# A change to a kernel

A Trainium2 kernel in raw Bass. Each change is traced through the code before it is run; then its result is given, and at the end why.

## The inputs

From the reference program:

~~~python
kernel_name = 'mk_adaln_d1_jaxref_r8_c0910b'
_drawn_inputs = setup_inputs
def setup_inputs(seed: int=0):
    np.random.seed(seed)
    _w = jnp.asarray
    def _L0_attn_setup():
        import jax, jax.numpy as jnp
        import numpy as np
        NUM_HEADS = 16
        BASE = 10000.0
        def _rope(t, cos_t, sin_t):
            k_max = t.shape[-1] // 2
            tr = t.reshape(*t.shape[:-1], k_max, 2)
            x0, x1 = (tr[..., 0], tr[..., 1])
            out = jnp.stack([cos_t * x0 - sin_t * x1, sin_t * x0 + cos_t * x1], axis=-1)
            return out.reshape(t.shape)
        key = jax.random.key(seed)
        ks = jax.random.split(key, 5)
        b, n, c = (4, 512, 128)
        return {'x': jax.random.normal(ks[0], (b, n, c), jnp.float32), 'W_qk': jax.random.normal(ks[1], (2 * c, c), jnp.float32) * 0.02, 'b_qk': jax.random.normal(ks[2], (2 * c,), jnp.float32) * 0.02, 'lepe_w': jax.random.normal(ks[3], (c, 1, 3), jnp.float32) * 0.1, 'lepe_b': jax.random.normal(ks[4], (c,), jnp.float32) * 0.02}
    _L0_attn_in = _L0_attn_setup()
    def _L0_ffn_setup():
        import jax, jax.numpy as jnp
        import numpy as np
        B, N, DIM = (2, 256, 128)
        HEADS, DIM_HEAD, EXPERTS = (8, 64, 8)
        SCALE = DIM_HEAD ** (-0.5)
        key = jax.random.key(seed)
        ks = jax.random.split(key, 6)
        dim_inner = HEADS * DIM_HEAD
        return {'x': jax.random.normal(ks[0], (B, N, DIM), jnp.float32), 'w_q': jax.random.normal(ks[1], (DIM, dim_inner), jnp.float32) * 0.02, 'w_k': jax.random.normal(ks[2], (DIM, dim_inner), jnp.float32) * 0.02, 'w_gate': jax.random.normal(ks[3], (DIM, HEADS * EXPERTS), jnp.float32) * 0.02, 'value_experts': jax.random.normal(ks[4], (EXPERTS, HEADS, DIM, DIM_HEAD), jnp.float32) * 0.02, 'output_experts': jax.random.normal(ks[5], (EXPERTS, HEADS, DIM_HEAD, DIM), jnp.float32) * 0.02}
    _L0_ffn_in = _L0_ffn_setup()
    _L0_c = _w((lambda *s: np.random.randn(*s).astype(np.float32) * 0.05)(4, 128))
    _L0_wmod = _w((lambda *s: np.random.randn(*s).astype(np.float32) * 0.05)(128, 6 * 128) * 128 ** (-0.5))
    _d = {'L0_attn_x': _L0_attn_in['x'], 'L0_attn_W_qk': _L0_attn_in['W_qk'], 'L0_attn_b_qk': _L0_attn_in['b_qk'], 'L0_attn_lepe_w': _L0_attn_in['lepe_w'], 'L0_attn_lepe_b': _L0_attn_in['lepe_b'], 'L0_ffn_w_q': _L0_ffn_in['w_q'], 'L0_ffn_w_k': _L0_ffn_in['w_k'], 'L0_ffn_w_gate': _L0_ffn_in['w_gate'], 'L0_ffn_value_experts': _L0_ffn_in['value_experts'], 'L0_ffn_output_experts': _L0_ffn_in['output_experts'], 'L0_c': _L0_c, 'L0_wmod': _L0_wmod}
    _x0 = _d['L0_attn_x']
    _d['L0_attn_x'] = jax.random.normal(jax.random.fold_in(jax.random.key(seed), 1), (4, 1024, 128), dtype=_x0.dtype)
    del _x0
    return _d
def setup_inputs(seed=0):
    import zlib
    import numpy as np
    out = dict(_drawn_inputs(seed))
    spreads = {}
    factors = {'L0_attn_W_qk': 8.0,
     'L0_attn_b_qk': 24.395,
     'L0_attn_lepe_b': 8.0,
     'L0_ffn_w_q': 8.0,
     'L0_ffn_w_k': 8.0,
     'L0_ffn_w_gate': 8.0,
     'L0_ffn_value_experts': 8.0,
     'L0_ffn_output_experts': 8.0}
    for name, (base, spread) in spreads.items():
        noise = np.random.default_rng([zlib.crc32(name.encode()), seed]).standard_normal(out[name].shape)
        drawn = base * np.exp(spread * noise) if base else spread * noise
        out[name] = jnp.asarray(drawn.astype(out[name].dtype))
    for name, factor in factors.items():
        out[name] = (out[name] * factor).astype(out[name].dtype)
    return out
~~~

## The kernel

This version passes the check below. Parts that the changes do not touch are left out, as marked.

~~~python
from contextlib import ExitStack
import numpy as np
import concourse.bass as bass
from concourse import mybir
B, N, C = 4, 1024, 128
T = N // 128
LH = 16
LD = C // LH
H, K, E = 8, 64, 8
HP = H // 2
EC = E * K // 128
SCALE = float(K) ** -0.5
# ... lines 13 to 15 left out
MOD_SA, MOD_CA, MOD_GA, MOD_SB, MOD_CB, MOD_GB = range(6)
CONSTS = {"ident": C, "rot": C, "rot_t": C, "same_head": C, "head_of": LH, "rank": E, "expert_of": EC,
# ... lines 18 to 22 left out
HEAD_ORDER = [(what, n) for what, ns in (
    ("max", (0, 1)), ("values", (0, 1)), ("score", (0,)), ("values", (2,)), ("score", (1,)),
    ("max", (2, 3)), ("score", (2,)), ("values", (3,)), ("score", (3,)),
# ... lines 26 to 34 stand in the diff
    ctx = ExitStack()
    with ctx:
        def sb(name, shape, dt=f32):
            return ctx.enter_context(nc.sbuf_tensor(name, shape, dt))
        per_batch = {}
        def sem(name, per=0):
            made = ctx.enter_context(nc.semaphore(name))
            per_batch[id(made)] = per
            return made
        def own(h):
            return slice(K * (h % 2), K * (h % 2) + K)
        def other(h):
            return own(h + 1)
        def tiles(ap, w=C):
            return ap.rearrange("p (t c) -> p t c", c=w)
        small_loaded = sem("small_loaded")
        proj_loaded = sem("proj_loaded")
# ... lines 52 to 58 left out
        var_ready = sem("var_ready", 2)
        rstd_ready = sem("rstd_ready", 2)
        xn_ready = sem("xn_ready", 2 * T)
        xnT_ps = sem("xnT_ps", 2)
        hT_ready = sem("hT_ready", 1)
        h2T_ready = sem("h2T_ready", 1)
# ... lines 65 to 83 left out
        att_ps = sem("att_ps", 1)
        den_ps = sem("den_ps", 1)
        den_ready = sem("den_ready", 1)
# ... lines 87 to 92 stand in the diff
        gate_ready = sem("gate_ready", 1)
        mask_ready = sem("mask_ready", 1)
        proj_ps = sem("proj_ps", 2 * HP)
        proj_ready = sem("proj_ready", 2 * HP)
        val_ps = sem("val_ps", T * E)
        val_first = sem("val_first", T)
        val_picked = sem("val_picked", T * (E - 1))
        val_ready = sem("val_ready", T)
        max_ps = sem("max_ps", T * H)
        max_ready = sem("max_ready", T * H)
        maxrow_ps = sem("maxrow_ps", H)
        maxrow_ready = sem("maxrow_ready", H)
        maxrow_in = sem("maxrow_in", 16 * H)
        q_hi_ready = sem("q_hi_ready", H)
        k_hi_ready = sem("k_hi_ready", H)
# ... lines 108 to 110 left out
        k_lo_ready = sem("k_lo_ready", H)
        score_ps = sem("score_ps", T * H)
        prob_ready = sem("prob_ready", T * H)
        av_ps = sem("av_ps", 2 * H)
        o_ready = sem("o_ready", 2 * H)
        gb_ready = sem("gb_ready", 1)
        selT_ps = sem("selT_ps", 1)
        selT_ready = sem("selT_ready", 1)
        oT_ps = sem("oT_ps", HP)
# ... lines 120 to 125 left out
        out_ready = sem("out_ready", 1)
        out_stored = sem("out_stored", 16)
        dve_step = sem("dve_step", DVE_STEPS)
# ... lines 129 to 136 left out
        ident = const("ident")
# ... lines 138 to 141 left out
        wq_sb, wk_sb = sb("wq_sb", [C, H * K]), sb("wk_sb", [C, H * K])
        wg_sb = sb("wg_sb", [C, H * E])
        v_w = sb("v_w", [C, E, H * K])
# ... lines 145 to 153 left out
        x_sb, x1_sb = sb("x_sb", [128, T, C]), sb("x1_sb", [128, T, C])
        modb, gb_sb = sb("modb", [C, 6]), sb("gb_sb", [C, 1])
        stats, mv, ve = sb("stats", [128, T, 6]), sb("mv", [128, T, 2]), sb("ve", [128, T])
        rstd = sb("rstd", [128, T])
        p_sb = sb("p_sb", [128, 2, P_AT[T]])
        spare = p_sb[:, :, :].rearrange("p a n -> p (a n)")
        xn, att, x1_next = (tiles(spare[:, i * N:(i + 1) * N]) for i in range(3))
# ... lines 161 to 169 stand in the diff
        yT, out_sb = v_flat[:, 2 * N:3 * N], tiles(v_flat[:, 3 * N:4 * N])
        o_sb = sb("o_sb", [128, T, H, K])
        qk = sb("qk", [128, 2, HP, N])
        q_hl, k_hh = sb("q_hl", [128, 3, N], f32r), sb("k_hh", [128, 3, N], f32r)
        q_hm, k_l1 = sb("q_hm", [128, 2, N], f32r), sb("k_l1", [128, 2, N], f32r)
        spread_all = qk[:, :, :, :].rearrange("p a h n -> p (a h) n")
# ... lines 176 to 184 left out
        top, best, sel = sb("top", [128, T * H]), sb("best", [128, T * H]), sb("sel", [128, T * H])
        gate = sb("gate", [128, T * H])
        m8, mrow = sb("m8", [128, 2, T]), sb("mrow", [T, 2, 128], f32r)
        rden = sb("rden", [128, 2, 4])
# ... lines 189 to 194 stand in the diff
                self.eng, self.held, self.start = eng, None, {}
                self.ahead = 0
                self.target = eng.alloc_register(f"{eng.engine.name}_target")
# ... lines 198 to 200 left out
            def __call__(self, sem, count):
                per = per_batch[id(sem)]
                count += any(sem is s for s in one_ahead.values()) + self.ahead * per
# ... lines 204 to 213 left out
        def _(sp):
# ... lines 215 to 221 left out
            for dst, src in small:
                sp.dma_start(dst, src).then_inc(small_loaded, 16)
            for dst, src in ((wq_sb[:], w_q), (wk_sb[:], w_k), (v_w[:], v_exp), (o_w[:], o_exp)):
                sp.dma_start(dst, src).then_inc(proj_loaded, 16)
            upto = Counts(sp)
            sp.wait_ge(x1_ready, upto(x1_ready, 1))
            sp.dma_start(x_sb[:], x_v[1, :, :, :]).then_inc(x_loaded, 16)
            def batch(b, load_next):
                for h in range(H):
                    sp.wait_ge(maxrow_ready, upto(maxrow_ready, h + 1))
                    sp.dma_start(q_hm[other(h).start:other(h).start + 1, h % 2, :].bitcast(f32),
                                 mrow[:, h % 2, :].bitcast(f32)).then_inc(maxrow_in, 16)
                if load_next:
                    sp.wait_ge(x1_ready, upto(x1_ready, 2))
                    sp.dma_start(x_sb[:], x_v[b + 2, :, :, :]).then_inc(x_loaded, 16)
                sp.wait_ge(out_ready, upto(out_ready, 1))
                sp.dma_start(out_v[b, :, :, :], out_sb[:]).then_inc(out_stored, 16)
# ... lines 239 to 243 left out
            sp.wait_ge(out_stored, 16 * B + 1)
        @block.gpsimd
        def _(pool):
            upto = Counts(pool)
            def deviations():
# ... lines 249 to 277 stand in the diff
        @block.scalar
        def _(act):
            act.wait_ge(small_loaded, 16 * SMALL_LOADS)
            nc.scalar.activation(sig_sb[:], cT_sb[:], ACT.Exp, scale=-1.0).then_inc(silu_exp_ready, 1)
            act.wait_ge(setup_ready, 1)
            upto = Counts(act)
# ... lines 284 to 290 stand in the diff
                nc.scalar.activation(conv[:], hT[:, 1:N + 1], ACT.Identity,
                                                      scale=lw_sb[:, 1:2], bias=lb_sb[:]).then_inc(conv_mid, 1)
            def exp_keys():
                act.wait_ge(kmin_ready, upto(kmin_ready, 1))
                nc.scalar.activation(ke, ke, ACT.Exp).then_inc(kexp_ready, 1)
            def exp_queries():
                act.wait_ge(qmin_ready, upto(qmin_ready, 1))
                nc.scalar.activation(qe, qe, ACT.Exp).then_inc(qexp_ready, 1)
            def modulated_2():
                act.wait_ge(xnT_ps, upto(xnT_ps, 2))
                nc.scalar.activation(h2T[:], bank(6, 2), ACT.Identity,
                                                       scale=modb[:, MOD_CB:MOD_CB + 1],
                                                       bias=modb[:, MOD_SB:MOD_SB + 1]).then_inc(h2T_ready, 1)
            def double(h):
                act.wait_ge(oT_ps, upto(oT_ps, h // 2 + 1))
                if h >= 4:
                    act.wait_ge(z_ready, upto(z_ready, EC * (h - 3)))
                src = bank(2, 2)[K * (h % 2):K * (h % 2 + 1)]
# ... lines 309 to 323 stand in the diff
                        if h >= 3:
                            act.wait_ge(score_ps, upto(score_ps, T * (h - 2)))
                        nc.scalar.activation(q_hl[own(h), h % 3, :], q, ACT.Copy).then_inc(q_hi_ready, 1)
                    elif step == 1:
# ... lines 328 to 337 stand in the diff
                    for n, j in enumerate(KEY_ORDER):
                        act.wait_ge(score_ps, upto(score_ps, T * h + n + 1))
                        src = bank(3, 2)[:, 128 * j:N] if j < 4 else bank(5)[:, 128 * (j - 4):512]
                        nc.scalar.activation(p_sb[:, h % 2, P_AT[j]:P_AT[j + 1]], src, ACT.Exp,
# ... lines 342 to 349 stand in the diff
                        what[0](what[1])
                    elif not last:
                        upto.ahead = 1
                        what()
                        upto.ahead = 0
                act.wait_ge(z_used, upto(z_used, H * EC))
                act.wait_ge(gb_ready, upto(gb_ready, 1))
                nc.scalar.activation(yT, bank(0, 2), ACT.Copy, scale=gb_sb[:]).then_inc(yT_ready, 1)
# ... lines 358 to 366 left out
        def _(dve):
            v = nc.vector
            steps = [0]
            for ahead in one_ahead.values():
                dve.sem_inc(ahead, 1)
# ... lines 372 to 378 left out
            v.memset(k_l1[:].bitcast(f32), 0.0).then_inc(dve_step, 1)
# ... lines 380 to 413 left out
            def link(ins):
                links[0] += 1
                ins.then_inc(dve_step, 1)
                dve.wait_ge(dve_step, upto(dve_step, base + links[0] - upto.ahead * DVE_STEPS))
# ... lines 418 to 426 left out
            def normalised(src, k):
                dve.wait_ge(rstd_ready, upto(rstd_ready, k + 1))
                for t in range(T):
                    v.tensor_scalar(xn[:, t, :], src[:, t, :], mv[:, t, 0:1], rstd[:, t:t + 1],
                                                     ALU.subtract, ALU.mult).then_inc(xn_ready, 1)
            def first_norm(nb):
                link(v.tensor_copy(modb[:], mod_sb[:, :, bass.ds(nb, 1)].rearrange("p m b -> p (m b)")))
                dve.sem_inc(mod_picked, 1)
                dve.wait_ge(x_loaded, upto(x_loaded, 16))
                variances(x_sb)
            def first_norm_2():
                normalised(x_sb, 0)
# ... lines 439 to 479 left out
            def residual(nb):
                dve.wait_ge(conv_ps, upto(conv_ps, 1))
                link(v.tensor_tensor(att[:], att[:], tiles(bank(6, 2)), ALU.add))
                link(v.tensor_tensor(att[:], att[:], ga_row[:, bass.ds(nb, 1), :].broadcast_to([128, T, C]), ALU.mult))
                v.tensor_tensor(x1_next[:], att[:], x_sb[:], ALU.add).then_inc(x1_ready, 1)
                dve.wait_ge(x1_ready, upto(x1_ready, 1))
                variances(x1_next)
            def second_norm():
                normalised(x1_next, 1)
            def batch(b, last):
                dve.wait_ge(logit_ps, upto(logit_ps, 1))
                link(v.tensor_scalar(lg[:], tiles(bank(2), E), SATURATED, None, ALU.min))
                v.tensor_reduce(top[:], lg[:], AX.X, ALU.max).then_inc(top_ready, 1)
                dve.wait_ge(top_ready, upto(top_ready, 1))
                link(v.tensor_tensor(eq[:], lg[:], top[:].unsqueeze(2).broadcast_to([128, T * H, E]), ALU.is_equal))
                link(v.tensor_tensor(eq[:], eq[:], const("rank").unsqueeze(1).broadcast_to([128, T * H, E]), ALU.mult))
                link(v.tensor_reduce(best[:], eq[:], AX.X, ALU.max))
                v.tensor_scalar(sel[:], best[:], -1.0, float(E), ALU.mult, ALU.add)
                link(v.tensor_tensor(mask[:], eq[:], best[:].unsqueeze(2).broadcast_to([128, T * H, E]), ALU.is_equal))
# ... lines 499 to 525 stand in the diff
                    v.tensor_tensor(q_hl[other(h), h % 3, :], qk[own(h), 0, h // 2, :],
                                    q_hl[own(h), h % 3, :].bitcast(f32), ALU.subtract).then_inc(q_lo_ready, 1)
                def upper_queries(h):
# ... lines 529 to 534 stand in the diff
                    link(v.reciprocal(rden[:, half, :], src[:, :, K]))
                    g = gate[:].rearrange("p (t h) -> p t h", h=H)[:, 4 * half:4 * half + 4, h]
# ... lines 537 to 552 stand in the diff
                        maxima(h + 1, (6, 7))
                        max_row(h + 1)
                    if h + 2 < H:
# ... lines 556 to 567 stand in the diff
                        dve.wait_ge(oT_ready, upto(oT_ready, h + 1))
                        dve.wait_ge(selB_ps, upto(selB_ps, h + 1))
                    if n >= 4:
# ... lines 571 to 586 stand in the diff
            first_norm_2()
            h_natural()
            keys_min()
            keys()
            queries_min()
            queries()
            keys_values()
            rotated()
            convolved()
            rotated_back()
# ... lines 597 to 604 stand in the diff
            links[0] = 0
            batch(B - 1, True)
        @block.tensor
        def _(pe):
            mm = nc.tensor.matmul
            pe.wait_ge(silu_ready, 1)
            for m in range(6):
                mm(bank(0)[:, m * B:(m + 1) * B], wmod_view(m), silu_sb[:], start=True, stop=True)
            for i in range(B):
                last = mm(bank(1)[:, i * C:(i + 1) * C], silu_sb[:, i:i + 1].broadcast_to([C, 128]), wmod_view(MOD_GA),
                          start=True, stop=True)
            last.then_inc(mod_ps_ready, 1)
            pe.wait_ge(setup_ready, 1)
            upto = Counts(pe)
            def transpose_tiles(first, src, signal, width=128, waits=None):
                for t in range(T):
                    if waits:
                        waits(t)
# ... lines 623 to 629 stand in the diff
                transpose_tiles(6, lambda t: hT[:, 1 + t * 128:1 + (t + 1) * 128], hn_ps)
            def keys():
                pe.wait_ge(hn_ready, upto(hn_ready, 1))
                for i in range(2):
                    mm(bank(6 + i), ones_sb[:], bk_sb[:].unsqueeze(1).broadcast_to([1, 4, C]), start=True, stop=True)
                    for t in range(4):
                        n = 4 * i + t
                        last = mm(bank(6 + i)[:, t * C:(t + 1) * C], hT[:, 1 + n * 128:1 + (n + 1) * 128],
                                  wqk_sb[:, C:2 * C], start=False, stop=True, skip_group_check=True)
                last.then_inc(k_ps, 1)
            def queries():
                pe.wait_ge(k_ready, upto(k_ready, 1))
                for i in range(2):
                    last = mm(bank(6 + i), wqk_sb[:, 0:C], hT[:, 1 + i * 512:1 + (i + 1) * 512], start=True, stop=True)
                last.then_inc(q_ps, 1)
            def keys_values():
                pe.wait_ge(qT_ready, upto(qT_ready, 1))
                for t in range(T):
                    last = mm(bank(6)[:, 0:C + 1], kn[:, t * C:(t + 1) * C], hn[:, t, :], start=t == 0, stop=t == T - 1)
                last.then_inc(kv_ps, 1)
            def rotated():
                pe.wait_ge(kv_ready, upto(kv_ready, 1))
                mm(bank(7)[:, 0:C], const("rot_t"), kv_sb[:], start=True, stop=True).then_inc(rkv_ps, 1)
            def rotated_back():
                pe.wait_ge(rkv_ready, upto(rkv_ready, 1))
                pe.wait_ge(kmean_ready, upto(kmean_ready, 1))
                mm(bank(6)[:, 0:C], const("rot"), rkv_sb[:], start=True, stop=True).then_inc(rrkv_ps, 1)
                for t in range(T):
                    last = mm(bank(7)[:, t * LH:(t + 1) * LH], qT[:, t * 128:(t + 1) * 128], kvz[:, C:C + LH],
                              start=True, stop=True)
                last.then_inc(den_ps, 1)
            def attended():
                pe.wait_ge(rrkv_ready, upto(rrkv_ready, 1))
                pe.wait_ge(den_ready, upto(den_ready, 1))
                for t in range(T):
                    last = mm(bank(6, 2)[:, t * C:(t + 1) * C], qT[:, t * 128:(t + 1) * 128], kvz[:, 0:C],
                              start=True, stop=True)
                last.then_inc(att_ps, 1)
            def conv_turned():
                pe.wait_ge(conv_ready, upto(conv_ready, 1))
                pe.wait_ge(att_ready, upto(att_ready, 1))
                transpose_tiles(6, lambda t: conv[:, t * 128:(t + 1) * 128], conv_ps)
# ... lines 672 to 704 stand in the diff
                        pe.wait_ge(max_ready, upto(max_ready, T * h + n - 1))
# ... lines 706 to 712 stand in the diff
                    q = q_hl[:, h % 3, t * 128:(t + 1) * 128]
                    w = 128 * (t + 1)
                    for at in range(0, w, 512):
                        to = min(at + 512, w)
                        mm(dst[:, at:to], q, k_hh[:, h % 3, at:to], start=True, stop=True)
                    mm(dst[:, w - 128:w], ident_b[:], causal_b[:], start=False, stop=True,
# ... lines 719 to 725 stand in the diff
                        pe.wait_ge(prob_ready, upto(prob_ready, T * h + n - 1))
                    else:
                        if h:
                            pe.wait_ge(prob_ready, upto(prob_ready, T * h))
                        pe.wait_ge(maxrow_in, upto(maxrow_in, 16 * (h + 1)))
                    dst, off = (bank(3, 2), 0) if j < 4 else (bank(5), 512)
                    if n == 0:
                        pe.wait_ge(q_hm_ready, upto(q_hm_ready, h + 1))
                        pe.wait_ge(k_lo_ready, upto(k_lo_ready, h + 1))
                    edge = max(512, 128 * (j + 1)) if j < 4 else N
                    spans = [(at, to) for at, to in ((128 * j, edge), (edge, N)) if at < to]
                    for k, q, start in ((k_hh[:, h % 3], q_hl[:, h % 3], True), (k_l1[:, h % 2], q_hm[:, h % 2], False)):
                        for at, to in spans:
                            last = mm(dst[:, at - off:to - off], k[:, j * 128:(j + 1) * 128], q[:, at:to], start=start,
# ... lines 740 to 743 left out
                def av_tile(h, i):
                    need = 1 + max(KEY_ORDER.index(j) for j in range(i + 1))
                    pe.wait_ge(prob_ready, upto(prob_ready, T * h + need))
                    half = i // 4
                    if i % 4 == 0 and h:
                        pe.wait_ge(o_ready, upto(o_ready, 2 * (h - 1) + half + 1))
                    for j in range(i + 1):
                        at = P_AT[j] + 128 * (i - j)
                        last = mm(bank(6 + half)[:, (i % 4) * (K + 1):(i % 4 + 1) * (K + 1)],
# ... lines 753 to 768 stand in the diff
                        if what == "row" and h + 1 < H:
                            max_row(h + 1)
                        if what == "score" and h < H:
# ... lines 772 to 783 stand in the diff
                        pe.wait_ge(z_ready, upto(z_ready, EC * h))
                    for i in range(2):
# ... lines 786 to 816 stand in the diff
def constants():
    p = np.arange(128)
# ... lines 819 to 823 left out
    parts = {
        "ident": np.eye(128),
# ... lines 826 to 858 left out
~~~

## The check

Each version is built for the chip and then run in the instruction-level simulator with its race detector on. The run must end, and the outputs must be finite and agree with the reference within bounds. A version can fail by a data race, a semaphore race, a deadlock, NaN or inf, wrong values, a read of memory that it has not written, or a refusal by the build. The simulator fills memory that was never written with NaN and refuses most reads of bytes that still belong to an earlier tile.

## Change 1, to the kernel above

~~~diff
--- before.py
+++ after.py
@@ -26,9 +26,10 @@
     ("max", (4, 5)), ("values", (4,)), ("score", (4, 5)),
     ("max", (6, 7)), ("values", (5,)), ("score", (6, 7)), ("row", (0,)), ("values", (6, 7)),
 ) for n in ns]
+VALUES_MAX = [(t, e) for t in (5, 6) for e in (1, 3, 5, 7)]
 P_AT = [128 * (T * j - j * (j - 1) // 2) for j in range(T + 1)]
 SMALL_LOADS = 10
-DVE_STEPS = 49
+DVE_STEPS = 48
 def adaln_block(nc, x, w_qk_t, b_q, b_k, lepe_w, lepe_b, w_q, w_k, w_gate, v_exp, o_exp, c_t, w_mod, consts, out):
     f32, bf16, u32, f32r = mybir.dt.float32, mybir.dt.bfloat16, mybir.dt.uint32, mybir.dt.float32r
     ALU, ACT, AX = mybir.AluOpType, mybir.ActivationFunctionType, mybir.AxisListType
@@ -87,6 +88,7 @@
         att_ready = sem("att_ready", 1)
         conv_ps = sem("conv_ps", 1)
         x1_ready = sem("x1_ready", 1)
+        x1_kept = sem("x1_kept", 1)
         logit_ps = sem("logit_ps", 1)
         top_ready = sem("top_ready", 1)
         topexp_ready = sem("topexp_ready", 1)
@@ -161,9 +163,9 @@
         conv, ke, qe, qT, kn = (spare[:, i * N:(i + 1) * N] for i in range(3, 8))
         lg, eq, mask = (spare[:, 4 * N + i * N // 2:4 * N + (i + 1) * N // 2].rearrange("p (t e) -> p t e", e=E)
                         for i in range(3))
-        selT = spare[0:H, 8 * N:8 * N + N // 2].bitcast(bf16)
         hT = sb("hT", [C, N + 2])
         h2T = sb("h2T", [C, N])
+        selT = h2T[0:H, 0:N // 2].bitcast(bf16)
         v_sb = sb("v_sb", [128, T, H, K + 1])
         v_flat = v_sb[:, :, :, :].rearrange("p t h k -> p (t h k)")
         hn = v_flat[:, 0:T * (C + 1)].rearrange("p (t c) -> p t c", c=C + 1)
@@ -189,6 +191,8 @@
         PS = ctx.enter_context(nc.psum_tensor("PS", [128, 8 * 512], f32))
         def bank(i, n=1):
             return PS[:, i * 512:(i + n) * 512]
+        def max_slot(h, t):
+            return bank(4 if h == 0 else 1, 2) if t >= 4 else bank(6 if h == 0 else 0)
         block = ctx.enter_context(nc.Block())
         class Counts:
             def __init__(self, eng, first=0):
@@ -249,29 +253,43 @@
                 for k in range(2):
                     pool.wait_ge(var_ready, upto(var_ready, k + 1))
                     nc.gpsimd.tensor_tensor(rstd[:], ve[:], half_sb[:], ALU.pow).then_inc(rstd_ready, 1)
+            def lower_keys(h):
+                if h >= 2:
+                    pool.wait_ge(k_lo_ready, upto(k_lo_ready, h))
+                    pool.wait_ge(score_ps, upto(score_ps, T * (h - 1)))
+                else:
+                    pool.wait_ge(val_ready, upto(val_ready, T if h else 6))
+                pool.wait_ge(k_hi_ready, upto(k_hi_ready, h + 1))
+                nc.gpsimd.tensor_tensor(k_l1[own(h), h % 2, :], qk[own(h), 1, h // 2, :],
+                                        k_hh[own(h), h % 3, :].bitcast(f32), ALU.subtract).then_inc(k_lo_ready, 1)
+            def keep_x1():
+                pool.wait_ge(x1_ready, upto(x1_ready, 1))
+                pool.sem_inc(wait_carried, 1)
+                nc.gpsimd.tensor_copy(x1_sb[:], x1_next).then_inc(x1_kept, 1)
             def batch(last):
                 pool.wait_ge(gate_ready, upto(gate_ready, 1))
                 for t in range(T):
+                    if t == 6:
+                        lower_keys(0)
+                        pool.wait_ge(k_lo_ready, upto(k_lo_ready, 1))
                     pool.wait_ge(val_picked, upto(val_picked, (E - 1) * (t + 1)))
                     v_t = v_sb[:, t, :, 0:K]
                     g_t = gate[:, t * H:(t + 1) * H].unsqueeze(2).broadcast_to([128, H, K])
                     nc.gpsimd.tensor_tensor(v_t, v_t, g_t, ALU.mult).then_inc(val_ready, 1)
-                for h in range(H):
-                    if h:
-                        pool.wait_ge(k_lo_ready, upto(k_lo_ready, h))
-                    else:
-                        pool.wait_ge(val_ready, upto(val_ready, T))
-                    pool.wait_ge(k_hi_ready, upto(k_hi_ready, h + 1))
-                    if h >= 2:
-                        pool.wait_ge(score_ps, upto(score_ps, T * (h - 1)))
-                    nc.gpsimd.tensor_tensor(k_l1[own(h), h % 2, :], qk[own(h), 1, h // 2, :],
-                                            k_hh[own(h), h % 3, :].bitcast(f32), ALU.subtract).then_inc(k_lo_ready, 1)
+                for h in range(1, H):
+                    lower_keys(h)
                 if not last:
+                    pool.wait_ge(k_lo_ready, upto(k_lo_ready, H))
                     upto.ahead = 1
                     deviations()
                     upto.ahead = 0
+                    pool.wait_ge(out_ready, upto(out_ready, 1))
+                    upto.ahead = 1
+                    keep_x1()
+                    upto.ahead = 0
                 upto.next_batch()
             deviations()
+            keep_x1()
             with pool.Fori(0, B - 1):
                 batch(False)
             batch(True)
@@ -284,7 +302,7 @@
             def modulated():
                 act.wait_ge(xnT_ps, upto(xnT_ps, 1))
                 act.wait_ge(mod_picked, upto(mod_picked, 1))
-                nc.scalar.activation(hT[:, 1:N + 1], bank(6, 2), ACT.Identity,
+                nc.scalar.activation(hT[:, 1:N + 1], bank(0, 2), ACT.Identity,
                                                       scale=modb[:, MOD_CA:MOD_CA + 1],
                                                       bias=modb[:, MOD_SA:MOD_SA + 1]).then_inc(hT_ready, 1)
                 act.wait_ge(hT_ready, upto(hT_ready, 1))
@@ -309,15 +327,6 @@
                 nc.scalar.activation(oT[0:K, h % 4, :], src, ACT.Copy)
                 nc.scalar.activation(oT[K:2 * K, h % 4, :], src, ACT.Copy).then_inc(oT_ready, 1)
             def batch(last):
-                act.wait_ge(top_ready, upto(top_ready, 1))
-                nc.scalar.activation(gate[:], top[:], ACT.Exp, scale=-1.0).then_inc(topexp_ready, 1)
-                act.wait_ge(out_stored, upto(out_stored, 0))
-                for t in range(T):
-                    act.wait_ge(proj_ps, upto(proj_ps, t + 1))
-                    nc.scalar.activation(qk[:, t % 2, t // 2, :], bank(4 + 2 * (t % 2), 2),
-                                         ACT.Copy).then_inc(proj_ready, 1)
-                    act.wait_ge(val_ps, upto(val_ps, E * t + 1))
-                    nc.scalar.activation(v_sb[:, t, :, 0:K], tiles(bank(E * t % 4), K), ACT.Copy).then_inc(val_first, 1)
                 def upper_parts(h, step):
                     q, k = qk[own(h), 0, h // 2, :], qk[own(h), 1, h // 2, :]
                     if step == 0:
@@ -328,10 +337,28 @@
                         nc.scalar.activation(k_hh[own(h), h % 3, :], k, ACT.Copy).then_inc(k_hi_ready, 1)
                     else:
                         nc.scalar.activation(k_hh[other(h), h % 3, :], k, ACT.Copy).then_inc(k_hh_ready, 1)
+                def projected(t):
+                    act.wait_ge(proj_ps, upto(proj_ps, t + 1))
+                    nc.scalar.activation(qk[:, t % 2, t // 2, :], bank(4 + 2 * (t % 2), 2),
+                                         ACT.Copy).then_inc(proj_ready, 1)
+                projected(0)
+                projected(1)
+                act.wait_ge(top_ready, upto(top_ready, 1))
+                nc.scalar.activation(gate[:], top[:], ACT.Exp, scale=-1.0).then_inc(topexp_ready, 1)
+                act.wait_ge(out_stored, upto(out_stored, 0))
+                for t in range(T):
+                    if 1 <= t <= 3:
+                        projected(2 * t)
+                        projected(2 * t + 1)
+                    act.wait_ge(val_ps, upto(val_ps, E * t + 1))
+                    nc.scalar.activation(v_sb[:, t, :, 0:K], tiles(bank(E * t % 4), K), ACT.Copy).then_inc(val_first, 1)
+                    if t == 1:
+                        act.wait_ge(proj_ready, upto(proj_ready, 2))
+                    if t in (1, 2):
+                        for step in range(3):
+                            upper_parts(t - 1, step)
                 act.wait_ge(proj_ready, upto(proj_ready, 2 * HP))
-                for h in range(2):
-                    for step in range(3):
-                        upper_parts(h, step)
+                act.wait_ge(x1_kept, upto(x1_kept, 1))
                 for h in range(H):
                     if h >= 2:
                         act.wait_ge(av_ps, upto(av_ps, 2 * (h - 1)))
@@ -342,8 +369,9 @@
                                              scale=SCALE).then_inc(prob_ready, 1)
                         if n in (1, 3, 5) and h + 2 < H:
                             upper_parts(h + 2, n // 2)
-                act.wait_ge(selT_ps, upto(selT_ps, 1))
-                nc.scalar.activation(selT[:], bank(6, 2)[0:H], ACT.Copy).then_inc(selT_ready, 1)
+                        if h == H - 1 and n == 1:
+                            act.wait_ge(selT_ps, upto(selT_ps, 1))
+                            nc.scalar.activation(selT[:], bank(0, 2)[0:H], ACT.Copy).then_inc(selT_ready, 1)
                 for what in (double, 0), (double, 1), modulated, (double, 2), (double, 3), exp_keys, (double, 4), \
                         (double, 5), exp_queries, (double, 6), (double, 7), modulated_2:
                     if isinstance(what, tuple):
@@ -499,27 +527,16 @@
                 dve.wait_ge(topexp_ready, upto(topexp_ready, 1))
                 link(v.tensor_scalar(gate[:], gate[:], 1.0, None, ALU.add))
                 v.reciprocal(gate[:], gate[:]).then_inc(gate_ready, 1)
-                for t in range(T):
-                    dve.wait_ge(val_first, upto(val_first, t + 1))
-                    for e in range(1, E):
-                        dve.wait_ge(val_ps, upto(val_ps, E * t + e + 1))
-                        dve.sem_inc(wait_carried, 1)
-                        pick = mask[:, t * H:(t + 1) * H, e:e + 1].bitcast(u32).broadcast_to([128, H, K])
-                        v.copy_predicated(v_sb[:, t, :, 0:K], pick, tiles(bank((E * t + e) % 4), K)).then_inc(val_picked, 1)
-                        dve.wait_ge(val_picked, upto(val_picked, (E - 1) * t + e))
-                S_ones = v.memset(v_sb[:, :, :, K:K + 1], 1.0)
-                S_ones.then_inc(mask_ready, 1)
                 def maxima(h, ns):
                     for n in ns:
                         t = MAX_ORDER[n]
                         dve.wait_ge(max_ps, upto(max_ps, T * h + n + 1))
-                        src = bank(1, 2)[:, 0:128 * (t + 1)] if t >= 4 else bank(0)[:, 0:128 * (t + 1)]
-                        v.tensor_reduce(m8[:, h % 2, t:t + 1], src, AX.X, ALU.max).then_inc(max_ready, 1)
+                        v.tensor_reduce(m8[:, h % 2, t:t + 1], max_slot(h, t)[:, 0:128 * (t + 1)], AX.X, ALU.max).then_inc(max_ready, 1)
                 def max_row(h):
                     dve.wait_ge(maxrow_ps, upto(maxrow_ps, h + 1))
                     if h >= 2:
                         dve.wait_ge(maxrow_in, upto(maxrow_in, 16 * (h - 1)))
-                    v.tensor_scalar(mrow[:, h % 2, :], bank(0)[0:T, 0:128], -1.0, None,
+                    v.tensor_scalar(mrow[:, h % 2, :], max_slot(h, 0)[0:T, 0:128], -1.0, None,
                                                          ALU.mult).then_inc(maxrow_ready, 1)
                 def lower_queries(h):
                     dve.wait_ge(q_hi_ready, upto(q_hi_ready, h + 1))
@@ -529,6 +546,24 @@
                     if h >= 2:
                         dve.wait_ge(score_ps, upto(score_ps, T * (h - 1)))
                     v.tensor_copy(q_hm[own(h), h % 2, :], q_hl[own(h), h % 3, :].bitcast(f32)).then_inc(q_hm_ready, 1)
+                for t in range(T):
+                    dve.wait_ge(val_first, upto(val_first, t + 1))
+                    for e in range(1, E):
+                        dve.wait_ge(val_ps, upto(val_ps, E * t + e + 1))
+                        dve.sem_inc(wait_carried, 1)
+                        pick = mask[:, t * H:(t + 1) * H, e:e + 1].bitcast(u32).broadcast_to([128, H, K])
+                        v.copy_predicated(v_sb[:, t, :, 0:K], pick, tiles(bank((E * t + e) % 4), K)).then_inc(val_picked, 1)
+                        if (t, e) in VALUES_MAX:
+                            maxima(0, (VALUES_MAX.index((t, e)),))
+                        dve.wait_ge(val_picked, upto(val_picked, (E - 1) * t + e))
+                    if t == 3:
+                        lower_queries(0)
+                        upper_queries(0)
+                    if t == 4:
+                        lower_queries(1)
+                    if t == 6:
+                        max_row(0)
+                v.memset(v_sb[:, :, :, K:K + 1], 1.0).then_inc(mask_ready, 1)
                 def heads_out(h, half):
                     dve.wait_ge(av_ps, upto(av_ps, 2 * h + half + 1))
                     src = bank(6 + half)[:, 0:4 * (K + 1)].rearrange("p (t k) -> p t k", k=K + 1)
@@ -537,16 +572,18 @@
                     link(v.tensor_tensor(rden[:, half, :], rden[:, half, :], g, ALU.mult))
                     v.tensor_tensor(o_sb[:, 4 * half:4 * half + 4, h, :], src[:, :, 0:K],
                                                     rden[:, half, :].unsqueeze(2).broadcast_to([128, 4, K]), ALU.mult).then_inc(o_ready, 1)
-                lower_queries(0)
-                upper_queries(0)
-                maxima(0, range(T))
-                lower_queries(1)
-                max_row(0)
-                for h in range(H + 1):
+                for h in range(H):
                     if h + 1 < H:
                         maxima(h + 1, range(4))
                         upper_queries(h + 1)
                         maxima(h + 1, (4, 5))
+                    if h == H - 1:
+                        v.tensor_copy(gb_sb[:], modb[:, MOD_GB:MOD_GB + 1]).then_inc(gb_ready, 1)
+                        dve.wait_ge(gb_ready, upto(gb_ready, 1))
+                        if not last:
+                            upto.ahead = 1
+                            first_norm(b + 1)
+                            upto.ahead = 0
                     if h >= 1:
                         heads_out(h - 1, 0)
                     if h + 1 < H:
@@ -556,12 +593,14 @@
                         lower_queries(h + 2)
                     if h >= 1:
                         heads_out(h - 1, 1)
-                v.tensor_copy(gb_sb[:], modb[:, MOD_GB:MOD_GB + 1]).then_inc(gb_ready, 1)
-                dve.wait_ge(gb_ready, upto(gb_ready, 1))
-                between = {0: [lambda: first_norm(b + 1)], 1: [first_norm_2], 7: [h_natural], 10: [keys_min],
-                           12: [keys], 13: [queries_min], 15: [queries], 16: [convolved], 18: [keys_values],
-                           20: [rotated], 22: [rotated_back], 24: [attended], 27: [lambda: residual(b + 1)],
-                           28: [second_norm]}
+                if not last:
+                    upto.ahead = 1
+                    first_norm_2()
+                    upto.ahead = 0
+                heads_out(H - 1, 0)
+                between = {5: [h_natural], 8: [keys_min], 10: [keys], 11: [queries_min], 13: [queries],
+                           14: [convolved], 16: [keys_values], 18: [rotated], 20: [rotated_back], 22: [attended],
+                           25: [lambda: residual(b + 1)], 27: [second_norm]}
                 for n in range(H * EC):
                     h, c = divmod(n, EC)
                     if c == 0:
@@ -571,16 +610,17 @@
                         dve.wait_ge(z_used, upto(z_used, n - 3))
                     v.scalar_tensor_tensor(z[:, n % 4, :], bank(4, 2), const("expert_of")[:, c:c + 1], oT[:, h % 4, :],
                                            ALU.is_equal, ALU.mult).then_inc(z_ready, 1)
+                    if n == 2:
+                        heads_out(H - 1, 1)
                     if not last:
                         upto.ahead = 1
                         for step in between.get(n, ()):
                             step()
                         upto.ahead = 0
                 dve.wait_ge(y_ps, upto(y_ps, 1))
+                dve.wait_ge(x1_kept, upto(x1_kept, 1))
                 v.tensor_tensor(out_sb, x1_sb[:], tiles(bank(2, 2)), ALU.add).then_inc(out_ready, 1)
                 if not last:
-                    dve.wait_ge(out_ready, upto(out_ready, 1))
-                    link(v.tensor_copy(x1_sb[:], x1_next))
                     assert links[0] == DVE_STEPS, links[0]
                 upto.next_batch()
             first_norm(0)
@@ -597,8 +637,6 @@
             attended()
             residual(0)
             second_norm()
-            link(v.tensor_copy(x1_sb[:], x1_next))
-            dve.sem_inc(wait_carried, 1)
             base, links[0] = base + links[0], 0
             with dve.Fori(0, B - 1) as b:
                 batch(b, False)
@@ -623,7 +661,7 @@
                     last = nc.tensor.transpose(bank(first, 2)[0:width, t * 128:(t + 1) * 128], src(t), ident)
                 last.then_inc(signal, 1)
             def x_turned():
-                transpose_tiles(6, lambda t: xn[:, t, :], xnT_ps,
+                transpose_tiles(0, lambda t: xn[:, t, :], xnT_ps,
                                 waits=lambda t: pe.wait_ge(xn_ready, upto(xn_ready, t + 1)))
             def h_turned():
                 pe.wait_ge(hT_ready, upto(hT_ready, 1))
@@ -672,33 +710,14 @@
             def x1_turned():
                 transpose_tiles(6, lambda t: xn[:, t, :], xnT_ps,
                                 waits=lambda t: pe.wait_ge(xn_ready, upto(xn_ready, T + t + 1)))
+            def projection(t):
+                if t >= 2:
+                    pe.wait_ge(proj_ready, upto(proj_ready, t - 1))
+                w = (wq_sb, wk_sb)[t % 2][:, t // 2 * 128:(t // 2 + 1) * 128]
+                for i in range(2):
+                    last = mm(bank(4 + 2 * (t % 2) + i), w, h2T[:, i * 512:(i + 1) * 512], start=True, stop=True)
+                last.then_inc(proj_ps, 1)
             def batch(last_batch):
-                pe.wait_ge(proj_loaded, 16 * 4)
-                pe.wait_ge(out_ready, upto(out_ready, 0))
-                pe.wait_ge(h2T_ready, upto(h2T_ready, 1))
-                for t in range(T):
-                    last = mm(bank(2)[:, t * H * E:(t + 1) * H * E], h2T[:, t * 128:(t + 1) * 128], wg_sb[:],
-                              start=True, stop=True)
-                last.then_inc(logit_ps, 1)
-                for t in range(T):
-                    if t >= 2:
-                        pe.wait_ge(proj_ready, upto(proj_ready, t - 1))
-                    w = (wq_sb, wk_sb)[t % 2][:, t // 2 * 128:(t // 2 + 1) * 128]
-                    for i in range(2):
-                        last = mm(bank(4 + 2 * (t % 2) + i), w, h2T[:, i * 512:(i + 1) * 512], start=True, stop=True)
-                    last.then_inc(proj_ps, 1)
-                    for e in range(E):
-                        n = E * t + e
-                        if n == 2:
-                            pe.wait_ge(top_ready, upto(top_ready, 1))
-                        if n >= 4:
-                            t4, e4 = divmod(n - 4, E)
-                            if e4:
-                                pe.wait_ge(val_picked, upto(val_picked, (E - 1) * t4 + e4))
-                            else:
-                                pe.wait_ge(val_first, upto(val_first, t4 + 1))
-                        mm(bank(n % 4), h2T[:, t * 128:(t + 1) * 128], v_w[:, e, :],
-                                          start=True, stop=True).then_inc(val_ps, 1)
                 def max_tile(h, n):
                     t = MAX_ORDER[n]
                     if n >= 2:
@@ -706,7 +725,7 @@
                     elif h:
                         pe.wait_ge(max_ready, upto(max_ready, T * h))
                         pe.wait_ge(maxrow_ready, upto(maxrow_ready, h))
-                    dst = bank(1, 2) if t >= 4 else bank(0)
+                    dst = max_slot(h, t)
                     if n == 0:
                         pe.wait_ge(q_lo_ready, upto(q_lo_ready, h + 1))
                         pe.wait_ge(k_hh_ready, upto(k_hh_ready, h + 1))
@@ -719,7 +738,7 @@
                                        skip_group_check=True).then_inc(max_ps, 1)
                 def max_row(h):
                     pe.wait_ge(max_ready, upto(max_ready, T * (h + 1)))
-                    nc.tensor.transpose(bank(0)[0:T, 0:128], m8[:, h % 2, :], ident).then_inc(maxrow_ps, 1)
+                    nc.tensor.transpose(max_slot(h, 0)[0:T, 0:128], m8[:, h % 2, :], ident).then_inc(maxrow_ps, 1)
                 def score_tile(h, n):
                     j = KEY_ORDER[n]
                     if n >= 2:
@@ -753,16 +772,44 @@
                                   p_sb[:, h % 2, at:at + 128], v_sb[:, j, h, :], start=j == 0, stop=j == i)
                     if i % 4 == 3:
                         last.then_inc(av_ps, 1)
+                pe.wait_ge(out_ready, upto(out_ready, 0))
+                for t in range(T):
+                    last = mm(bank(2)[:, t * H * E:(t + 1) * H * E], h2T[:, t * 128:(t + 1) * 128], wg_sb[:],
+                              start=True, stop=True)
+                last.then_inc(logit_ps, 1)
+                for t in range(T):
+                    if 1 <= t <= 3:
+                        projection(2 * t)
+                        projection(2 * t + 1)
+                    for e in range(E):
+                        n = E * t + e
+                        if n == 2:
+                            pe.wait_ge(top_ready, upto(top_ready, 1))
+                        if n >= 4:
+                            t4, e4 = divmod(n - 4, E)
+                            if e4:
+                                pe.wait_ge(val_picked, upto(val_picked, (E - 1) * t4 + e4))
+                            else:
+                                pe.wait_ge(val_first, upto(val_first, t4 + 1))
+                        mm(bank(n % 4), h2T[:, t * 128:(t + 1) * 128], v_w[:, e, :],
+                                          start=True, stop=True).then_inc(val_ps, 1)
+                        if (t, e) == VALUES_MAX[0]:
+                            pe.wait_ge(proj_ready, upto(proj_ready, 2 * HP))
+                        if (t, e) in VALUES_MAX:
+                            max_tile(0, VALUES_MAX.index((t, e)))
+                        if (t, e) == (T - 1, 0):
+                            max_row(0)
                 pe.wait_ge(val_picked, upto(val_picked, T * (E - 1)))
                 pe.wait_ge(val_first, upto(val_first, T))
-                pe.wait_ge(proj_ready, upto(proj_ready, 2 * HP))
-                for n in range(T):
-                    max_tile(0, n)
-                max_row(0)
-                for h in range(H + 1):
+                pe.wait_ge(maxrow_ready, upto(maxrow_ready, 1))
+                for h in range(H):
                     if h == 1:
                         pe.wait_ge(val_ready, upto(val_ready, T))
                         pe.wait_ge(mask_ready, upto(mask_ready, 1))
+                    if h == H - 1:
+                        pe.wait_ge(max_ready, upto(max_ready, T * H))
+                        pe.wait_ge(maxrow_ready, upto(maxrow_ready, H))
+                        transpose_tiles(0, lambda t: sel[:, t * H:(t + 1) * H], selT_ps, width=H)
                     for what, n in HEAD_ORDER:
                         if what == "max" and h + 1 < H:
                             max_tile(h + 1, n)
@@ -772,12 +819,10 @@
                             score_tile(h, n).then_inc(score_ps, 1)
                         if what == "values" and h >= 1:
                             av_tile(h - 1, n)
-                pe.wait_ge(o_ready, upto(o_ready, 2 * H))
-                transpose_tiles(6, lambda t: sel[:, t * H:(t + 1) * H], selT_ps, width=H)
-                pe.wait_ge(selT_ready, upto(selT_ready, 1))
                 def turn_pair(h):
                     if h:
                         pe.wait_ge(oT_ready, upto(oT_ready, h))
+                    pe.wait_ge(o_ready, upto(o_ready, 2 * (h + 2)))
                     transpose_tiles(2, lambda t: o_sb[:, t, h:h + 2, :].rearrange("p h k -> p (h k)"), oT_ps)
                 def spread_experts(h):
                     if h:
@@ -786,31 +831,60 @@
                         last = mm(bank(4 + i), row_of_b[:, h * 128:(h + 1) * 128], selT[:, i * 512:(i + 1) * 512],
                                   start=True, stop=True)
                     last.then_inc(selB_ps, 1)
+                pe.wait_ge(prob_ready, upto(prob_ready, T * H))
                 turn_pair(0)
+                pe.wait_ge(selT_ready, upto(selT_ready, 1))
                 spread_experts(0)
-                between = {1: x_turned, 3: h_turned, 6: keys, 9: queries, 13: keys_values, 15: rotated,
-                           17: rotated_back, 20: attended, 22: conv_turned, 27: x1_turned}
+                for n in range(4):
+                    av_tile(H - 1, n)
+                if not last_batch:
+                    upto.ahead = 1
+                    x_turned()
+                    upto.ahead = 0
+                for n in range(4, T):
+                    av_tile(H - 1, n)
+                between = {1: h_turned, 4: keys, 7: queries, 11: keys_values, 13: rotated,
+                           15: rotated_back, 18: attended, 20: conv_turned, 27: x1_turned}
                 for n in range(H * EC):
                     h, c = divmod(n, EC)
                     pe.wait_ge(z_ready, upto(z_ready, n + 1))
+                    if not last_batch and n == 0:
+                        upto.ahead = 1
+                        pe.wait_ge(hT_ready, upto(hT_ready, 1))
+                        upto.ahead = 0
                     for i in range(2):
                         last = mm(bank(i), o_w[:, n, :], z[:, n % 4, i * 512:(i + 1) * 512],
                                   start=n == 0, stop=n == H * EC - 1)
                     last.then_inc(z_used, 1)
+                    if c == 2 and h % 2 == 0 and h + 2 < H:
+                        turn_pair(h + 2)
                     if c == 0 and h + 1 < H:
-                        if h % 2:
-                            turn_pair(h + 1)
                         spread_experts(h + 1)
+                    if n == 1:
+                        pe.wait_ge(o_ready, upto(o_ready, 2 * H))
                     if not last_batch and n in between:
                         upto.ahead = 1
                         between[n]()
                         upto.ahead = 0
+                if not last_batch:
+                    upto.ahead = 1
+                    pe.wait_ge(h2T_ready, upto(h2T_ready, 1))
+                    projection(0)
+                    upto.ahead = 0
                 pe.wait_ge(yT_ready, upto(yT_ready, 1))
                 transpose_tiles(2, lambda t: yT[:, t * 128:(t + 1) * 128], y_ps)
+                if not last_batch:
+                    upto.ahead = 1
+                    projection(1)
+                    upto.ahead = 0
                 upto.next_batch()
             for step in (x_turned, h_turned, keys, queries, keys_values, rotated, rotated_back, attended, conv_turned,
                          x1_turned):
                 step()
+            pe.wait_ge(h2T_ready, upto(h2T_ready, 1))
+            pe.wait_ge(proj_loaded, 16 * 4)
+            projection(0)
+            projection(1)
             with pe.Fori(0, B - 1):
                 batch(False)
             batch(True)
~~~

### Trace

1. The hunks in order.
   - Constants: `VALUES_MAX` holds eight (t, e) pairs and `DVE_STEPS` goes 49→48.
   - New semaphore `x1_kept`. `selT` moves from `spare` at 8N to `h2T[0:H, 0:N // 2]`.
   - `max_slot`: head 0 uses banks 4-5 and 6, later heads 1-2 and 0.
   - Pool: `lower_keys`, `keep_x1`, and head 0's lower keys at t == 6.
   - ACT: `modulated` reads banks 0-1, projections are interleaved with values, upper parts come earlier, and `selT` is copied inside head 7.
   - DVE: head-0 maxima inside the values loop, `first_norm` in head 7, `first_norm_2` before `heads_out(7, 0)`, the `between` steps about two earlier, x1 copies removed.
   - PE: `x_turned` in banks 0-1, projections 0 and 1 one batch ahead, selection transposes at head 7, `turn_pair` at c == 2, head 7's values after the head loop.

2. Step count. Removed from the loop is one `link(v.tensor_copy(x1_sb[:], x1_next))`. The memset never used `link`, and `first_norm` only moved. 49-1 = 48 agrees with the assert. Ahead links subtract `upto.ahead * DVE_STEPS`, so their position within the batch does not matter.

3. `selT` over `h2T`. 512 fp32 columns give 1024 bf16, which covers `selT[:, i*512:(i+1)*512]`. The last h2T reads are the value matmuls; ACT writes after `selT_ps`, which PE raises later in its in-order matmul stream. The last selT read is `spread_experts(7)` at n = 24. The next h2T write, `modulated_2`, waits `xnT_ps` 2, from `x1_turned` at n = 27. Ordered at both ends.

4. Projections. PE's 0 and 1 fill banks 4-5 and 6-7 after `h2T_ready`. The selB banks were last read by z 31, and `z_ready` 32 is awaited. Banks 6-7 were read by `modulated_2`, which raises `h2T_ready`. Projection 2 waits `proj_ready` 1 and projection 7 waits 6. ACT takes 2,3 at t = 1, 4,5 at t = 2 and 6,7 at t = 3, as PE does. Upper parts of heads 0 and 1 read only pair 0 of `qk`, and `act.wait_ge(proj_ready, upto(proj_ready, 2))` at t = 1 covers that same-engine read. The removed `h2T_ready` and `proj_loaded` waits now stand before the first projection.

5. Does head 0's maximum collide with projections or values? At (5, 1) PE waits `proj_ready` 8, so banks 4-7 are free; values use 0-3. Tile 0 goes out after value 41, and DVE reads it after picking (5, 1). Tile 2 at (5, 5) waits `max_ready` 1, from DVE (5, 1). Tile 7 at (6, 7) waits 6, from DVE (6, 3). At (7, 0) `max_row(0)` waits 8, reached at DVE (6, 7). Value 56 before it needs `val_picked` 46, while DVE has 49 when it waits `maxrow_ps`. There is no cycle. Operands are ready: `lower_queries(0)` runs at t = 3 after ACT's `q_hi_ready` at t = 1. Before the heads PE waits `maxrow_ready` 1, freeing bank 6.

6. Pool. At t = 6 `lower_keys(0)` waits `val_ready` 6 and `k_hi_ready` 1, both already possible. The k_l1 slot's previous reader, head 6 of the earlier batch, precedes the PE work on which ACT's signal depends. Head 1 waits `val_ready` 8. Both inputs lie in SBUF.

7. x1. Could the copy read an overwritten `x1_next`, or clobber x1 in use? Prologue `keep_x1` gives 1; batch 0 needs 1 in ACT and in DVE. Batch 0's Pool waits `out_ready` 1 and `x1_ready` 2 before copying, giving 2, which batch 1 awaits. ACT's first exp over columns 2N-3N waits `x1_kept`, and the later `residual` write follows those exps. Pool's `wait_carried` increment has no printed waiter. One outcome per batch, and the counts match.

8. Early norm. p_sb half 0 is columns 0 to 4.5N. `first_norm_2` writes xn at 0-N after `heads_out(6, 1)` saw `av_ps` 14, so head 6's probabilities are consumed; head 7 uses the other half. `conv` at 3N is written after `xnT_ps`, also later. ke and qe are touched only after `k_ps` and `q_ps`, which follow head 7's values on PE, as does the hn write over v_sb. modb's old gate is saved with `gb_ready` awaited before the rewrite. Pool reaches `deviations` after `k_lo_ready` 8, which needs scores only of heads 0-5. x for b+1 was requested a batch earlier.

9. Banks 0-1 at the tail. At head 7 PE waits `max_ready` 64 and `maxrow_ready` 8, then transposes sel. ACT copies after exp n = 1. PE waits `selT_ready`, later runs `x_turned` there, and waits next-batch `hT_ready` before the n = 0 output matmul. `turn_pair(0)` enters banks 2-3 after `prob_ready` 64 and `o_ready` 4. In the prologue banks 0-1 hold the modulation products; the evacuation lines are left out, ACT's printed prologue reads neither bank, and GpSimd cannot read PSUM according to the Trainium skill's PSUM page. `xn_ready` comes from DVE after `first_norm`.

10. Does PE hang at the start of the z loop? DVE: `heads_out(7, 0)` needs `av_ps` 15, from tiles 0-3. `x_turned` needs only `first_norm_2`, which stands before it. `hT_ready` needs ACT doubles 0 and 1, fed by `turn_pair(0)`. PE n = 0 then calls `spread_experts(1)`, waiting `z_ready` 4: DVE z 0-3 need no `z_used`, and `heads_out(7, 1)` at n = 2 needs tiles 4-7, already issued. PE n = 1 waits `o_ready` 16 before `h_turned` takes banks 6-7.

11. Middle trips. PE n = 4: `spread_experts(2)` waits z 8; DVE z 7 needs `z_used` 4. `keys` waits `hn_ready`, from DVE n = 5. PE 7 waits `k_ready` from DVE 10, needing `z_used` 7, while 8 are given. PE 11 waits DVE 13, needing 10; its exponent waits `double(4)`, fed by `turn_pair(4)` at PE 10. PE 13 waits DVE 16 (13 used, 14 given). PE 15/DVE 18, PE 18/DVE 20 and PE 20/DVE 22 hold likewise. DVE 24 needs `double(6)`, fed at PE 18.

12. Last trips. PE 24 waits z 28; DVE issues z 27 before `second_norm`. DVE 25 needs `z_used` 22 and `conv_ps` from PE 20. PE 27 waits xn tiles from DVE 27, whose z needs 24 used. DVE 28 needs selB 8 from PE 24. `double(h)` for h >= 4 waits `z_ready` EC(h-3), so the oT slots are free.

13. Weighing. No fault follows from the printed lines. The riskiest new access is `x_turned` in banks 0-1, where selT and the output accumulation also live; `pe.wait_ge(selT_ready, ...)` and the ahead `hT_ready` wait close it. What remains open is the unseen prologue evacuation and the aliases in lines left out. The forecast is a pass.

Verdict before the run: it passes the check (chance of passing: 82 in 100).

### Result

The version passed the check.

## Why change 1 passed

A near version failed with a data race:

~~~text
RaceCondition: Serialization hazard (Pool instruction with Q7 core 0 reading SBUF partitions 64-79 then Pool instruction with Q7 core 4 reading SBUF partitions 64-79): the earlier instruction is Pool instruction #24 and engine Pool is only synchronized with Pool instructions through #23 when the current instruction issues; two Q7 cores both reading, or both writing, the same 16 SBUF partitions at the same time can corrupt data and hang the Pool engine (seen on trn2 hardware). Make the Pool engine wait for the earlier instruction's completion before it issues the current one.
Earlier instruction:
[cut]
~~~

From that version to this one:

~~~diff
--- before.py
+++ after.py
@@ -280,4 +280,5 @@
                     lower_keys(h)
                 if not last:
+                    pool.wait_ge(k_lo_ready, upto(k_lo_ready, H))
                     upto.ahead = 1
                     deviations()
~~~

The narrowest place is on Pool, between `lower_keys(7)` and the next batch's `deviations()`. `own(7)` is partitions 64-127, and Q7 cores are counted from an operand's start partition, so core 0 reads 64-79. `deviations()` works on all 128 partitions of `ve` and `half_sb`, so core 4 reads 64-79.

The message states the rule: two cores must not both read, or both write, the same 16 partitions at once. The Trainium skill's GPSIMD page adds that consecutive Pool instructions are no barrier between cores.

Before the change, `first_norm` ran in the z loop, after `heads_out(7, 1)`. That needed head 7's scores, and PE starts those only after `k_lo_ready` reaches 8, so `var_ready` implied that `lower_keys(7)` was complete.

The change moves `first_norm(b + 1)` ahead of `heads_out(6, 0)`, and `var_ready` no longer implies this. The added `pool.wait_ge(k_lo_ready, upto(k_lo_ready, H))` restores the order directly. The near version lacks exactly that line, and its message shows core 0 then core 4 reading 64-79. The pair is likely `lower_keys(7)` and the first `deviations()` operation, since the message names only instruction #24.

`lower_keys(0)` and the gating both start at partition 0. The step from the gating to `lower_keys(1)` changes the start to 64 and is covered by the wait on `val_ready` 8; each later `lower_keys(h)` waits for `k_lo_ready` h.

The trace in hindsight. The forecast was right, but the trace did not reach the riskiest point. Step 8 came nearest: "Pool reaches `deviations` after `k_lo_ready` 8" states the deciding wait, yet uses it only to argue that the early norm does not hang. Step 6 checks Pool's slots and counts without the core-to-partition map. Step 13 names `x_turned` in banks 0-1 as the riskiest access instead.



Steps 9 and 13 left open the prologue evacuation of banks 0-1 and the aliases in left-out lines; the pass settles these for the simulator only. Behaviour on the chip was not run.

To carry over. When a change lets a Pool instruction start earlier, compare the start partitions of neighbouring Pool operands; where different Q7 cores then touch the same 16 partitions, look for a wait on the earlier instruction's completion, direct or implied through other engines.
